# A change to a kernel

A Trainium2 kernel in raw Bass. Each change is traced through the code before it is run; then its result is given, and at the end why.

## The inputs

From the reference program:

~~~python
kernel_name = 'mk_lm_tower_d1_tok_ids1024_r4_27d7bc'
~~~

The reference program's inputs, by name, type and shape:

~~~text
x: int32 [16, 512]
L0_tok_emb_0: float32 [5000, 256]
L0_tok_proj_0: float32 [256, 256]
L0_tok_emb_1: float32 [5000, 64]
L0_tok_proj_1: float32 [256, 64]
L0_tok_emb_2: float32 [15000, 16]
L0_tok_proj_2: float32 [256, 16]
L0_tok_emb_3: float32 [7000, 4]
L0_tok_proj_3: float32 [256, 4]
L0_attn_ln1_w: float32 [256]
L0_attn_ln1_b: float32 [256]
L0_attn_Wqk: float32 [64, 256]
L0_attn_bqk: float32 [64]
L0_attn_Wv: float32 [512, 256]
L0_attn_bv: float32 [512]
L0_attn_Wg: float32 [512, 256]
L0_attn_bg: float32 [512]
L0_attn_Wo: float32 [256, 512]
L0_attn_bo: float32 [256]
L0_attn_ln2_w: float32 [256]
L0_attn_ln2_b: float32 [256]
L0_attn_gamma: float32 [4, 64]
L0_attn_beta: float32 [4, 64]
L0_attn_pos_emb: float32 [65]
L0_ffn_w_router: float32 [256]
L0_ffn_W1: float32 [256, 1024]
L0_ffn_b1: float32 [1024]
L0_ffn_W2: float32 [1024, 256]
L0_ffn_b2: float32 [256]
~~~

## The kernel

This version passes the check below. Parts that the changes do not touch are left out, as marked.

~~~python
from contextlib import ExitStack
import numpy as np
import concourse.bass as bass
from concourse import mybir
ALU = mybir.AluOpType
ACT = mybir.ActivationFunctionType
AX = mybir.AxisListType
F32 = mybir.dt.float32
F32R = mybir.dt.float32r
I32 = mybir.dt.int32
P = 128
BATCHES, SEQ = 16, 512
TILES = SEQ // P
# ... lines 14 to 17 left out
D, DC = 256, 2
QK, GROUP, MAX_REL = 64, 64, 32
H, HC = 512, 4
F, FC = 1024, 8
TOP = 256
EPS = 1e-5
# ... lines 24 to 31 left out
def build(nc, a, out):
    ctx = ExitStack()
    with ctx:
# ... lines 35 to 67 left out
        ln2w_all, ln2b_all, router_all = (all_rows[:, i, :] for i in range(3))
# ... lines 69 to 77 left out
        zT = pair("zT", [P, DC, SEQ])
        stats = [sb(f"stats{i}", [P, TILES, 6]) for i in range(3)]
        mv = [sb(f"mv{i}", [P, TILES, 2]) for i in range(3)]
# ... lines 81 to 84 left out
        gate = sb("gate", [P, HC, SEQ])
        qk_act = gate[:, 0:2, :]
        x2 = gate[:, 2:4, :].rearrange("p a (b d) -> p (a b) d", d=D)
        scaled = sb("scaled", [P, 2, SEQ])
        heads = sb("heads", [P, 2, SEQ])
        lk = sb("lk", [P, TILES, 2, QK], F32R)
        v = sb("v", [P, TILES, H])
        attnT = sb("attnT", [P, TILES, P])
        kv = [sb(name, [P, H], F32R) for name in ("kv_hi_hi", "kv_lo_hi")]
# ... lines 94 to 104 left out
        y_split = [x[:, :, :].rearrange("p c n -> p (c n)").rearrange("p (t d) -> p t d", d=D) for x in zT]
# ... lines 106 to 117 left out
        ps = ctx.enter_context(nc.psum_tensor("ps", [P, 8, 512], F32))
# ... lines 119 to 125 left out
        for name, per in dict(
            rowsT_ps=4, rows_hi=4, rows_lo=4, h_ps=2, h=2, h_plus=1,
            stat0=4, mv0=4, arg0=1, rstd0=1, shift0=1, stat1=4, mv1=4, arg1=1, rstd1=1,
            stat2=4, mv2=4, arg2=1, rstd2=1, shift2=1,
            z=4, zT_ps=4, zT_hi=2, zT_lo=2,
            qk_ps=1, qk=3, scaled=4, rope=6, lq_hi=3, lq_lo=1,
            v_ps=4, v=4, v_hi=4, v_lo=4, gate_ps=4, gate=4,
            lkT_ps=1, lk_hi=1, lk_lo=1, quad_ps=1, pre=2, attn=2,
            kv_ps=4, kv_hi=2, kv_lo=1, out_ps=4, prod=4, gated_hi=4, gated_lo=4,
            wo_ps=2, t2=4, h2=4, y=4, score=4, one_plus=1, base=4,
# ... lines 136 to 171 left out
        def after(eng, name, b, k=None):
            per = PER[name]
            k = per - 1 if k is None else k
            if isinstance(b, int) and b < 0:
                return
            eng.wait_ge(sems[name], b * per + (k + 1))
# ... lines 178 to 197 left out
        def done(ins, name):
            ins.then_inc(sems[name], 1)
# ... lines 200 to 211 left out
        def f32(ap):
            return ap.bitcast(F32)
        def mm3(eng, o, lhs, rhs, start, stop, shared=False):
            eng.matmul(o, lhs[0], rhs[0], start=start, stop=False, skip_group_check=shared)
            eng.matmul(o, lhs[1], rhs[0], start=False, stop=False, skip_group_check=shared)
            return eng.matmul(o, lhs[0], rhs[1], start=False, stop=stop, skip_group_check=shared)
        def both(p, f):
            return f(p[0]), f(p[1])
        def tok(t):
            return slice(P * t, P * t + P)
        def half(t):
            return slice(D * (t % 2), D * (t % 2) + D)
        raw_proj = gate[:, 0:2, :].rearrange("p a n -> p (a n)")[:, 0:EC * D].rearrange("p (c n) -> p c n", c=EC)
# ... lines 225 to 230 left out
        raw_1 = [x.rearrange("p (c n) -> p c n", c=1) for x in rec_half]
        raw_2 = [x.rearrange("p (c n) -> p c n", c=FC // 2) for x in rec_half]
        before = scaled[:, 0, 0:P]
        bv_raw = junk[0:1, :]
        first_row = {"v": heads[:, 0, :], "g": heads[:, 1, :], "qk": scaled[:, 1, 0:P]}
        bo_raw, b2_raw = (h_plus[0:1, i:i + 2, :].rearrange("p a n -> p (a n)") for i in (0, 2))
        SPLIT = dict(proj=1, qk=2, v=3, g=4, o=5, w1=7, w2=9)
# ... lines 238 to 243 stand in the diff
        def _(sp):
            sp.dma_start(ids[:, 0:BATCHES * TILES], a["ids"]).then_inc(s_ids, 16)
            sp.dma_start(raw_proj, a["w_proj"]).then_inc(s_stage["proj"], 16)
            sp.dma_start(early[:, :], a["early"]).then_inc(s_early, 16)
            sp.dma_start(before, a["before"]).then_inc(s_before, 16)
            sp.dma_start(pos_row[:, :], a["pos"]).then_inc(s_pos, 16)
            sp.dma_start(raw_qk, a["w_qk"]).then_inc(s_stage["qk"], 16)
# ... lines 251 to 290 left out
        def _(pool):
# ... lines 292 to 298 left out
            def gather(b, between=None):
# ... lines 300 to 305 left out
                if between:
                    between()
# ... lines 308 to 312 left out
            def root(i, b):
                after(pool, f"arg{i}", b)
                after(pool, ("z", "h2", "base")[i], b - 1)
                done(pool.tensor_tensor(rstd[i][:, :], arg[i][:, :], neg_half[:, :], ALU.pow), f"rstd{i}")
                if i != 1:
                    after(pool, f"rstd{i}", b)
                    done(pool.tensor_tensor(shift[i][:, :], neg_mean[i][:, :], rstd[i][:, :], ALU.mult), f"shift{i}")
                if i == 2:
                    after(pool, "base", b - 1)
# ... lines 322 to 327 stand in the diff
                                        ln2b_all.unsqueeze(1).to_broadcast([P, TILES, D]), ALU.add), "h_plus")
            def scatter(b):
                after(pool, "base", b)
                after(pool, "slot", b)
                after(pool, "weight", b)
                done(pool.tensor_copy(rec[:, :, TOKEN].bitcast(I32), token_rows[:, bass.ds(b * TILES, TILES)]), "token")
                after_apart(pool, ("token", b, 0))
# ... lines 335 to 356 left out
            def step(b, first=False, second=False, last=False):
                if not first:
                    root(2, b - 1)
                if not first and not second:
# ... lines 361 to 369 left out
                if last:
# ... lines 371 to 374 left out
            step(1, second=True)
            with pool.Fori(2, BATCHES - 1) as b:
                step(b)
            step(BATCHES - 1, last=True)
            root(2, BATCHES - 1)
            scatter(BATCHES - 1)
            put_final(BATCHES - 2)
            put_final(BATCHES - 1)
        @block.scalar
        def _(sc):
            def split_hi(k, w, raw):
                if k in ("qk", "v", "g"):
# ... lines 387 to 393 stand in the diff
                else:
                    after(sc, "h_ps", b, 0)
                done(sc.activation(rowsT[0][:, t % 2, :], ps[:, bank, 0:EC * P], ACT.Copy), "rows_hi")
            def switch_table(function):
                sc.activation(table_probe[:, 1:2], table_probe[:, 0:1], function)
            def take_h(b, p, bank=1):
                after(sc, "h_ps", b, p)
                after(sc, "z", b - 1)
                after(sc, "h_plus", b - 1)
                done(sc.activation(h[:, 2 * p:2 * p + 2, :], ps[:, bank, :].rearrange("p (t n) -> p t n", t=2),
                                   ACT.Copy, scale=float(D ** 0.5)), "h")
            def make_z(b, p):
                after(sc, "shift0", b)
                for t in (2 * p, 2 * p + 1):
                    item(sc, "zT_ps", b, t - 2)
                    done(sc.activation(z[:, t % 2, 1:D], h[:, t, 1:D], ACT.Identity, bias=shift[0][:, t:t + 1],
                                       scale=rstd[0][:, t:t + 1]), "z")
            def make_y(b, p):
                after(sc, "shift2", b)
                scattered(sc, b - 1)
                for t in (2 * p, 2 * p + 1):
                    done(sc.activation(y[:, t, :], x2[:, t, :], ACT.Identity, bias=shift[2][:, t:t + 1],
                                       scale=rstd[2][:, t:t + 1]), "y")
            def make_base(b):
# ... lines 418 to 420 left out
                for t in range(TILES):
                    done(sc.activation(base[:, t, :], x2[:, t, :], ACT.Identity, bias=shift[2][:, t:t + 1],
                                       scale=one_plus[:, t:t + 1]), "base")
            def zT_hi(b, p):
                after(sc, "zT_ps", b, 2 * p + 1)
                after(sc, "gate_ps", b - 1)
                done(sc.activation(
                    zT[0][:, :, D * p:D * p + D].rearrange("p c (t x) -> p t c x", x=P),
                    ps[:, p, :].rearrange("p (t c x) -> p t c x", t=2, c=DC), ACT.Copy), "zT_hi")
            def take_qk(b):
                after(sc, "qk_ps", b)
                after(sc, "gated_lo", b - 1)
                done(sc.activation(qk_act[:, 0, :], ps[:, 0, :], ACT.Silu, bias=b_qk), "qk")
                for here, there in ((slice(0, QK), slice(QK, P)), (slice(QK, P), slice(0, QK))):
                    done(sc.activation(qk_act[here, 1, :], ps[there, 0, :], ACT.Silu, bias=b_qk[there, :]), "qk")
# ... lines 436 to 440 left out
                    else:
                        after(sc, "rope", b, 2 if j else 0)
                    done(sc.activation(scaled[:, j, :], qk_act[:, j, :], ACT.Identity,
                                       bias=head_bias[:, 2 * p + j:2 * p + j + 1],
                                       scale=head_gain[:, 2 * p + j:2 * p + j + 1]), "scaled")
            def take_v(b, ts):
# ... lines 447 to 453 stand in the diff
                    after(sc, "scaled", b)
                else:
                    after(sc, "base", b - 1)
                done(sc.activation(gate[:, e, :], ps[:, e % 2, :], ACT.Silu, bias=b_g[:, e:e + 1]), "gate")
            def take_ys(b):
                after(sc, "ys_ps", b)
                done(sc.activation(ys[0][:, :, :], ps[:, 7, :].rearrange("p (c n) -> p c n", c=DC), ACT.Copy), "ys_hi")
            def gelu(b, g):
                after(sc, "ff1_ps", b, g)
                item(sc, "hid_lo", b, g - 2)
                for f in (2 * g, 2 * g + 1):
                    done(sc.activation(act[:, g % 2, TOP * (f % 2):TOP * (f % 2) + TOP], ps[:, 5 + 2 * (g % 2), half(f)],
                                       ACT.Gelu_apprx_tanh, bias=b_1[:, f:f + 1]), "act")
            def hid_hi(b, g):
                after(sc, "act", b, 2 * g + 1)
                after(sc, "ff2_ps", b - 1, g)
                done(sc.activation(hid[0][:, g, :], act[:, g % 2, :], ACT.Copy), "hid_hi")
            def take_lk(b):
                after(sc, "lkT_ps", b)
                after(sc, "kv_ps", b - 1)
                done(sc.activation(lk[:, :, 0, :], ps[:, 3, 0:TILES * QK].rearrange("p (t c) -> p t c", c=QK),
                                   ACT.Copy), "lk_hi")
            def v_hi(b, ts):
                for t in ts:
                    after(sc, "v", b, t)
                    after(sc, "wo_ps", b - 1)
                    done(sc.activation(v_split[0][:, t, :], v[:, t, :], ACT.Copy), "v_hi")
            def gated_hi(b, e):
                after(sc, "prod", b, e)
                after(sc, "kv_ps", b)
                done(sc.activation(gated[0][:, e, :], gate[:, e, :], ACT.Copy), "gated_hi")
            def lq_hi(b):
                after(sc, "rope", b, 2)
                after(sc, "out_ps", b - 1)
                for o in (lq[0][0:QK, :], lq[0][QK:P, :], lq[1][0:QK, :]):
                    done(sc.activation(o, heads[0:QK, 0, :], ACT.Copy), "lq_hi")
            def take_kv(b):
                after(sc, "kv_ps", b)
                after(sc, "out_ps", b - 1)
                done(sc.activation(kv[0][:, :], ps[:, 3, :], ACT.Copy), "kv_hi")
                done(sc.activation(kv[1][QK:P, :], ps[0:QK, 3, :], ACT.Copy), "kv_hi")
            def router_tanh(b):
                after(sc, "score", b)
                after(sc, "weight", b - 1)
                done(sc.activation(half_tanh[:, :], score[:, :], ACT.Tanh, scale=0.5 / SCORE_SCALE), "tanh")
            sc.wait_ge(s_pool_set, 5)
            split_hi("proj", w_proj, raw_proj)
            for t in range(TILES):
                rows_hi(0, t, FIRST_ROWS[t])
            for p in range(2):
                take_h(0, p, FIRST_H[p])
            switch_table(ACT.Silu)
            split_hi("qk", w_qk, raw_qk)
            make_z(0, 0)
            make_z(0, 1)
            zT_hi(0, 0)
            zT_hi(0, 1)
# ... lines 511 to 514 left out
            def step(b, first=False, second=False, last=False):
                more = not last
# ... lines 517 to 522 left out
                    make_y(b - 1, 1)
                scale_heads(b, 1)
                if first:
                    split_hi("o", w_o, raw_o)
                    sc.wait_ge(s_stage["w1"], 16 * DC)
                    for c in range(DC):
# ... lines 529 to 555 stand in the diff
                if more:
# ... lines 557 to 566 stand in the diff
                    return
                if first:
                    sc.wait_ge(s_stage["w2"], 16 * 2)
                    for i in range(2):
                        sc.activation(w_2[0][:, bass.ts(i, FC // 2), :], raw_2[i], ACT.Copy).then_inc(s_whi, 1)
# ... lines 572 to 588 stand in the diff
            step(0, first=True)
            step(1, second=True)
            with sc.Fori(2, BATCHES - 1) as b:
                step(b)
            step(BATCHES - 1, last=True)
            make_y(BATCHES - 1, 0)
# ... lines 595 to 597 left out
            sc.activation(y_split[0], y, ACT.Copy).then_inc(s_y_hi, 1)
            router_tanh(BATCHES - 1)
            make_base(BATCHES - 1)
            take_ys(BATCHES - 1)
            for g in range(FC // 2):
                gelu(BATCHES - 1, g)
                hid_hi(BATCHES - 1, g)
        @block.vector
        def _(ve):
# ... lines 607 to 639 left out
            def normal_stats(i, b, p, x):
                for t in (2 * p, 2 * p + 1):
                    done(ve.bn_stats(stats[i][:, t, :], x(t)), f"stat{i}")
                after_apart(ve, (f"stat{i}", b, 2 * p + 1))
                for t in (2 * p, 2 * p + 1):
                    done(ve.bn_aggr(mv[i][:, t, :], stats[i][:, t, :]), f"mv{i}")
            def root_arg(i, b, scale, add):
                after(ve, f"mv{i}", b)
                after(ve, f"rstd{i}", b - 1)
                if i != 1:
# ... lines 650 to 656 stand in the diff
            def h_stats(b, p):
                after(ve, "h", b, p)
                normal_stats(0, b, p, lambda t: h[:, t, :])
                if p == 1:
                    root_arg(0, b, 1.0 + EPS, EPS * EPS)
            def zT_lo(b, p):
                after(ve, "zT_hi", b, p)
                o = zT[1][:, :, D * p:D * p + D].rearrange("p c (t x) -> p t c x", x=P)
                hi = f32(zT[0][:, :, D * p:D * p + D]).rearrange("p c (t x) -> p t c x", x=P)
                done(ve.tensor_tensor(o, ps[:, p, :].rearrange("p (t c x) -> p t c x", t=2, c=DC), hi,
                                      ALU.subtract), "zT_lo")
# ... lines 668 to 676 left out
            def split_lq(b):
                after(ve, "lq_hi", b)
                done(ve.tensor_tensor(lq[1][QK:P, :], heads[0:QK, 0, :], f32(lq[0][0:QK, :]), ALU.subtract), "lq_lo")
            def take_ys(b):
                after(ve, "ys_hi", b)
                done(ve.tensor_tensor(ys[1][:, :, :], ps[:, 7, :].rearrange("p (c n) -> p c n", c=DC), f32(ys[0][:, :, :]),
                                      ALU.subtract), "ys_lo")
# ... lines 684 to 686 left out
            def split_v(b, ts):
                after(ve, "wo_ps", b - 1)
                for t in ts:
                    after(ve, "v_hi", b, t)
                    done(ve.tensor_tensor(v_split[1][:, t, :], v[:, t, :], f32(v_split[0][:, t, :]),
                                          ALU.subtract), "v_lo")
            def result(b):
                after(ve, "ff2_ps", b)
                sel_loaded(ve, b)
                final_put(ve, b - 1)
                for k in range(SLOT_TILES):
                    done(ve.scalar_tensor_tensor(final[:, k, :], ps[:, 6, half(k)], sel[:, k, WEIGHT:WEIGHT + 1],
                                                 sel[:, k, D:2 * D], ALU.mult, ALU.add), "final")
            def take_lk(b):
                after(ve, "lk_hi", b)
                done(ve.tensor_tensor(lk[:, :, 1, :], ps[:, 3, 0:TILES * QK].rearrange("p (t c) -> p t c", c=QK),
                                      f32(lk[:, :, 0, :]), ALU.subtract), "lk_lo")
            def take_quad(b):
                after(ve, "quad_ps", b)
                blocks = [slice(GROUP * g, GROUP * g + GROUP) for g in range(2)]
                for g, r in enumerate(blocks):
                    done(ve.scalar_tensor_tensor(
                        pre[r, :, :], ps[r, 2, :].rearrange("p (t x) -> p t x", x=P)[:, :, r], 1.0 / GROUP,
                        rel_bias[r, :].unsqueeze(1).to_broadcast([GROUP, TILES, GROUP]), ALU.mult, ALU.add), "pre")
            def mask_quad(b):
                after(ve, "out_ps", b - 1)
                blocks = [slice(GROUP * g, GROUP * g + GROUP) for g in range(2)]
                for g, r in enumerate(blocks):
                    after(ve, "pre", b, g)
# ... lines 716 to 727 stand in the diff
                after(ve, "wo_ps", b, p)
# ... lines 729 to 750 stand in the diff
                    after(ve, "y", b, t)
                    item(ve, "score", b, t - 2)
                    done(ve.scalar_tensor_tensor(junk[:, half(t)], y[:, t, :], SCORE_SCALE, router_all, ALU.mult, ALU.mult,
                                                 accum_out=score[:, t:t + 1]), "score")
            def count_higher(b, ts):
                after(ve, "srow_ps", b)
                after(ve, "slot", b - 1)
                for t in ts:
                    room = junk8[:, SEQ * t:SEQ * t + SEQ]
                    earlier = ties[:, SEQ - P - P * t:2 * SEQ - P - P * t]
                    done(ve.scalar_tensor_tensor(room, ps[:, 4, :], score[:, t:t + 1], earlier, ALU.subtract, ALU.is_gt,
                                                 accum_out=rank[:, t:t + 1]), "rank")
            def make_slot(b):
                after(ve, "rank", b)
                scattered(ve, b - 1)
                done(ve.tensor_copy(slot[:, :], rank[:, :]), "slot")
            def make_weight(b):
                after(ve, "tanh", b)
                scattered(ve, b - 1)
                done(ve.tensor_scalar(rec[:, :, WEIGHT], half_tanh[:, :], 0.5, 0.5, ALU.mult, ALU.add), "weight")
            ve.wait_ge(s_early, 16)
            ve.wait_ge(s_before, 16)
            ve.tensor_scalar(head_gain[0:QK, 2:4], head_gain[0:QK, 2:4], 1.0 / SEQ, None, ALU.mult).then_inc(s_set, 1)
            ve.tensor_scalar(head_bias[0:QK, 2:4], head_bias[0:QK, 2:4], 1.0 / SEQ, None, ALU.mult).then_inc(s_set, 1)
# ... lines 775 to 785 left out
            for t in range(TILES):
                rows_lo(0, t, FIRST_ROWS[t])
            h_stats(0, 0)
            h_stats(0, 1)
# ... lines 790 to 794 left out
            zT_lo(0, 0)
            zT_lo(0, 1)
# ... lines 797 to 801 left out
            ve.wait_ge(s_attn_set, 1)
            ve.wait_ge(s_rel, 16 * 2)
            def step(b, first=False, second=False, last=False):
                more = not last
                rope(b, 0)
                if first:
# ... lines 808 to 852 stand in the diff
                if last:
                    take_ys(b - 1)
                    wo_stats(b, 0)
                    wo_stats(b, 1)
                    split_hidden(b - 1, 0)
                    tail2(b, 0)
                    tail2(b, 1)
                    split_hidden(b - 1, 1)
                    split_hidden(b - 1, 2)
                    return
# ... lines 863 to 879 stand in the diff
                step(b)
            step(BATCHES - 1, last=True)
            scores(BATCHES - 1, 0)
            scores(BATCHES - 1, 1)
            split_hidden(BATCHES - 2, 3)
            ve.wait_ge(s_y_hi, 1)
            ve.tensor_tensor(y_split[1], y, f32(y_split[0]), ALU.subtract).then_inc(s_y_lo, 1)
            after(ve, "h_ps", BATCHES - 1)
            for t in range(TILES):
                count_higher(BATCHES - 1, (t,))
                after(ve, "rank", BATCHES - 1, t)
                ve.tensor_scalar(picks[t], slots, rank[:, t:t + 1], None, ALU.is_equal).then_inc(s_pick, 1)
            make_slot(BATCHES - 1)
            make_weight(BATCHES - 1)
            result(BATCHES - 2)
            take_ys(BATCHES - 1)
            for g in range(FC // 2):
                split_hidden(BATCHES - 1, g)
            result(BATCHES - 1)
        @block.tensor
        def _(pe):
            def bias_products(k):
# ... lines 902 to 905 left out
                if k == "g":
                    for e in range(HC):
                        for c in range(DC):
                            m = pe.matmul(ps[:, 4, e:e + 1], raw_g[:, c, tok(e)], ln1_b[:, c:c + 1],
                                          start=(c == 0), stop=(c == 1))
                if k == "v":
# ... lines 912 to 923 stand in the diff
            def embed_mm(b, t, bank=1):
                after(pe, "rows_lo", b, t)
                if t == 0:
                    after(pe, "gate", b - 1)
                if t == 2 and bank == 1:
                    after(pe, "h", b, 0)
                for c in range(EC):
                    m = mm3(pe, ps[:, bank, half(t)], both(rowsT, lambda x: x[:, t % 2, tok(c)]),
                            both(w_proj, lambda x: x[:, c, :]), c == 0, c == EC - 1)
                if t % 2:
                    done(m, "h_ps")
            def z_T(b, p):
                after(pe, "rows_lo", b)
                after(pe, "h", b)
                for t in (2 * p, 2 * p + 1):
                    after(pe, "z", b, t)
                    for c in range(DC):
                        m = pe.transpose(ps[:, t // 2, D * (t % 2) + P * c:D * (t % 2) + P * c + P],
                                         z[:, t % 2, tok(c)], ident)
                    done(m, "zT_ps")
            def qk(b):
                after(pe, "zT_lo", b)
                for c in range(DC):
                    m = mm3(pe, ps[:, 0, :], both(w_qk, lambda x: x[:, c, :]),
                            both(zT, lambda x: x[:, c, :]), c == 0, c == 1)
                done(m, "qk_ps")
            def vs(b, ts):
                after(pe, "prod", b - 1)
# ... lines 952 to 960 stand in the diff
                if e < 2:
                    after(pe, "qk", b)
                else:
                    after(pe, "gate", b, e - 2)
                for c in range(DC):
# ... lines 966 to 973 stand in the diff
                        m = pe.transpose(ps[:, 7, TOP * c + P * k:TOP * c + P * k + P], sel[:, k, tok(c)], ident)
                done(m, "ys_ps")
            def picked(b):
                pe.wait_ge(s_y_hi, 1)
                pe.wait_ge(s_y_lo, 1)
                after(pe, "act", b - 1)
                for c in range(DC):
                    for t in range(TILES):
                        pe.wait_ge(s_pick, t + 1)
                        for i in range(2):
                            m = pe.matmul(ps[:, 7, TOP * c:TOP * c + TOP], y_split[i][:, t, tok(c)], picks[t],
                                          start=(t == 0 and i == 0), stop=(t == TILES - 1 and i == 1))
                done(m, "ys_ps")
            def ff1(b, g):
# ... lines 988 to 992 left out
                for f in (2 * g, 2 * g + 1):
                    for c in range(DC):
                        m = mm3(pe, ps[:, 5 + 2 * (g % 2), half(f)], both(w_1, lambda x: x[:, c, tok(f)]),
                                both(ys, lambda x: x[:, c, :]), c == 0, c == 1)
                done(m, "ff1_ps")
            def ff2(b, gs):
                for g in gs:
                    after(pe, "hid_lo", b, g)
                    if g == 0:
                        after(pe, "final", b - 1)
                        pe.matmul(ps[:, 6, :], ones[:, :], b2_rows[:, :], start=True, stop=False, skip_group_check=True)
                    for f in (2 * g, 2 * g + 1):
                        for k in range(SLOT_TILES):
                            slots = slice(TOP * (f % 2) + P * k, TOP * (f % 2) + P * k + P)
                            for i, j in ((0, 0), (1, 0), (0, 1)):
                                m = pe.matmul(ps[:, 6, half(k)], hid[i][:, g, slots], w_2[j][:, f, :],
                                              start=False, stop=(f == FC - 1 and j == 1),
                                              skip_group_check=True)
                    done(m, "ff2_ps")
            def quad(b):
                after(pe, "rope", b)
                after(pe, "v", b)
                for t in range(TILES):
                    m = pe.matmul(ps[:, 2, tok(t)], heads[QK:P, 1, tok(t)], heads[QK:P, 0, tok(t)],
                                  start=True, stop=True)
                done(m, "quad_ps")
                for t in range(TILES):
                    m = pe.transpose(ps[:, 3, QK * t:QK * t + QK], heads[0:QK, 1, tok(t)], ident[0:QK, 0:QK])
                done(m, "lkT_ps")
            def kvs(b):
                after(pe, "lk_lo", b)
                for t in range(TILES):
                    after(pe, "v_lo", b, t)
                    pe.matmul(ps[:, 3, :], lk[:, t, :, :], v_split[0][:, t, :], start=(t == 0), stop=(t == TILES - 1),
                              skip_group_check=True)
                    m = pe.matmul(ps[0:QK, 3, :], lk[:, t, 0, :], v_split[1][:, t, :], start=False,
                                  stop=(t == TILES - 1), skip_group_check=True)
                    done(m, "kv_ps")
            def outs(b, e):
                bank = 2 if e % 2 == 0 else 4
# ... lines 1033 to 1038 stand in the diff
                if e >= 2:
                    after(pe, "prod", b, e - 2)
                for i in range(2):
                    pe.matmul(ps[:, bank, :], kv[i][:, tok(e)], lq[i][:, :], start=(i == 0), stop=False,
                              skip_group_check=True)
                for t in range(TILES):
                    m = pe.matmul(ps[:, bank, tok(t)], v[:, t, tok(e)], attnT[:, t, :],
                                  start=False, stop=True, skip_group_check=True)
                done(m, "out_ps")
            def project(b, p):
                after(pe, "gated_lo", b)
                pe.matmul(ps[:, 3 + p, :], ones[:, :], bo_rows[:, :], start=True, stop=False, skip_group_check=True)
                for t in (2 * p, 2 * p + 1):
                    for e in range(HC):
                        m = mm3(pe, ps[:, 3 + t // 2, half(t)], both(gated, lambda x: x[:, e, tok(t)]),
                                both(w_o, lambda x: x[:, e, :]), False, e == HC - 1, shared=True)
                    if t % 2:
                        done(m, "wo_ps")
            def score_row(b):
                after(pe, "score", b)
                after(pe, "t2", b)
                for t in range(TILES):
                    m = pe.transpose(ps[:, 4, tok(t)], score[:, t:t + 1].to_broadcast([P, P]), ident)
                done(m, "srow_ps")
# ... lines 1063 to 1067 left out
            for t in range(TILES):
                rows_T(0, t, FIRST_ROWS[t])
# ... lines 1070 to 1074 left out
            embed_mm(0, 0, FIRST_H[0])
            embed_mm(0, 1, FIRST_H[0])
            bias_products("qk")
            embed_mm(0, 2, FIRST_H[1])
            embed_mm(0, 3, FIRST_H[1])
            bias_products("g")
            bias_products("v")
            z_T(0, 0)
            z_T(0, 1)
            pe.wait_ge(s_wlo, SPLIT["qk"])
            def step(b, first=False, second=False, last=False):
                more = not last
                qk(b)
                if first:
                    pe.wait_ge(s_set, 9)
# ... lines 1090 to 1126 stand in the diff
                    for g in (1, 2, 3):
# ... lines 1128 to 1137 stand in the diff
                if first:
# ... lines 1139 to 1151 stand in the diff
                    ff2(b - 1, (0,))
            step(0, first=True)
            step(1, second=True)
            with pe.Fori(2, BATCHES - 1) as b:
                step(b)
            step(BATCHES - 1, last=True)
            score_row(BATCHES - 1)
            ff2(BATCHES - 2, (2, 3))
# ... lines 1160 to 1162 left out
            ff2(BATCHES - 1, range(FC // 2))
def constants():
    half = QK // 2
    inv = (np.float32(10000.0) ** (-np.arange(half, dtype=np.float32) / np.float32(half))).astype(np.float32)
# ... lines 1167 to 1175 left out
def kernel(**inputs):
# ... lines 1177 to 1191 left out
    def swap(x):
        return np.concatenate([x[QK // 2:], x[:QK // 2]])
# ... lines 1194 to 1241 left out
~~~

## The check

Each version is built for the chip and then run in the instruction-level simulator with its race detector on. The run must end, and the outputs must be finite and agree with the reference within bounds. A version can fail by a data race, a semaphore race, a deadlock, NaN or inf, wrong values, a read of memory that it has not written, or a refusal by the build. The simulator fills memory that was never written with NaN and refuses most reads of bytes that still belong to an earlier tile.

## Change 1, to the kernel above

~~~diff
--- before.py
+++ after.py
@@ -238,6 +238,7 @@
         SCALED = dict(qk=DC, v=2 * DC + 1, g=3 * DC + 1)
         N_CONST = 16 * 5
         FIRST_ROWS, FIRST_H = (0, 5, 6, 7), (1, 2)
+        ROWS_BANK, V_BANK = (7, 0, 7, 0), (2, 3, 5, 7)
         WARMING = 16
         block = ctx.enter_context(nc.Block())
         @block.sync
@@ -322,6 +323,7 @@
                     done(pool.tensor_tensor(one_plus[:, :], rstd[2][:, :], one[:, :], ALU.add), "one_plus")
             def add_ln2b(b):
                 after(pool, "rope", b)
+                after(pool, "v_lo", b)
                 after(pool, "h", b)
                 after(pool, "h2", b - 1)
                 done(pool.tensor_tensor(h_plus[:, :, :], h[:, :, :],
@@ -387,7 +389,8 @@
                     sc.wait_ge(s_scaled, SCALED[k])
                 sc.wait_ge(s_stage[k], 16)
                 sc.activation(w[0][:, :, :], raw, ACT.Copy).then_inc(s_whi, 1)
-            def rows_hi(b, t, bank=0):
+            def rows_hi(b, t, bank=None):
+                bank = ROWS_BANK[t] if bank is None else bank
                 after(sc, "rowsT_ps", b, t)
                 if t < 2:
                     after(sc, "h_ps", b - 1)
@@ -447,7 +450,7 @@
                 for t in ts:
                     after(sc, "v_ps", b, t)
                     after(sc, "out_ps", b - 1)
-                    done(sc.activation(v[:, t, :], ps[:, 2 + t % 2, :], ACT.Silu), "v")
+                    done(sc.activation(v[:, t, :], ps[:, V_BANK[t], :], ACT.Silu), "v")
             def take_gate(b, e):
                 after(sc, "gate_ps", b, e)
                 if e < 2:
@@ -529,27 +532,27 @@
                         sc.activation(w_1[0][:, c:c + 1, :], raw_1[c], ACT.Copy).then_inc(s_whi, 1)
                 take_v(b, (2, 3))
                 v_hi(b, (2, 3))
+                take_gate(b, 0)
                 lq_hi(b)
-                take_gate(b, 0)
                 take_gate(b, 1)
+                take_lk(b)
                 if not first:
                     router_tanh(b - 1)
                     make_base(b - 1)
-                take_lk(b)
+                if more:
+                    rows_hi(b + 1, 0)
                 take_gate(b, 2)
                 take_gate(b, 3)
                 if more:
-                    rows_hi(b + 1, 0)
+                    rows_hi(b + 1, 1)
                 take_kv(b)
+                gated_hi(b, 0)
+                if more:
+                    take_h(b + 1, 0)
+                    rows_hi(b + 1, 2)
+                gated_hi(b, 1)
                 if not first:
                     switch_table(ACT.Gelu_apprx_tanh)
-                if more:
-                    rows_hi(b + 1, 1)
-                gated_hi(b, 0)
-                if more:
-                    rows_hi(b + 1, 2)
-                    take_h(b + 1, 0)
-                gated_hi(b, 1)
                 if more:
                     rows_hi(b + 1, 3)
                 gated_hi(b, 2)
@@ -557,10 +560,10 @@
                     if not first:
                         take_ys(b - 1)
                     take_h(b + 1, 1)
+                    gated_hi(b, 3)
                 if last:
                     take_ys(b - 1)
-                gated_hi(b, 3)
-                if last:
+                    gated_hi(b, 3)
                     for g in range(FC // 2):
                         gelu(b - 1, g)
                         hid_hi(b - 1, g)
@@ -572,17 +575,18 @@
                 if not first:
                     gelu(b - 1, 0)
                     hid_hi(b - 1, 0)
+                    gelu(b - 1, 1)
                 make_z(b + 1, 0)
                 if not first:
-                    gelu(b - 1, 1)
                     hid_hi(b - 1, 1)
                 zT_hi(b + 1, 0)
-                make_z(b + 1, 1)
                 if not first:
                     gelu(b - 1, 2)
                     hid_hi(b - 1, 2)
+                make_z(b + 1, 1)
+                zT_hi(b + 1, 1)
+                if not first:
                     gelu(b - 1, 3)
-                zT_hi(b + 1, 1)
                 switch_table(ACT.Silu)
                 if not first:
                     hid_hi(b - 1, 3)
@@ -650,7 +654,8 @@
                     after(ve, f"shift{i}", b - 1)
                     ve.tensor_scalar(neg_mean[i][:, :], mv[i][:, :, 0], -1.0, None, ALU.mult)
                 done(ve.tensor_scalar(arg[i][:, :], mv[i][:, :, 1], scale, add, ALU.mult, ALU.add), f"arg{i}")
-            def rows_lo(b, t, bank=0):
+            def rows_lo(b, t, bank=None):
+                bank = ROWS_BANK[t] if bank is None else bank
                 after(ve, "rows_hi", b, t)
                 done(ve.tensor_tensor(rowsT[1][:, t % 2, :], ps[:, bank, 0:EC * P], f32(rowsT[0][:, t % 2, :]),
                                       ALU.subtract), "rows_lo")
@@ -716,12 +721,13 @@
                     done(ve.scalar_tensor_tensor(attnT[r, :, r], pre[r, :, :], 0.0, pre[r, :, :],
                                                  ALU.max, ALU.mult), "attn")
             def split_kv(b):
-                after(ve, "kv_hi", b)
+                after(ve, "kv_hi", b, 0)
                 done(ve.tensor_tensor(kv[1][0:QK, :], ps[0:QK, 3, :], f32(kv[0][0:QK, :]), ALU.subtract), "kv_lo")
-            def take_out(b, e):
+            def gate_out(b, e):
                 after(ve, "out_ps", b, e)
                 after(ve, "gate", b, e)
                 done(ve.tensor_tensor(gate[:, e, :], ps[:, 2 if e % 2 == 0 else 4, :], gate[:, e, :], ALU.mult), "prod")
+            def split_gated(b, e):
                 after(ve, "gated_hi", b, e)
                 done(ve.tensor_tensor(gated[1][:, e, :], gate[:, e, :], f32(gated[0][:, e, :]), ALU.subtract), "gated_lo")
             def wo_stats(b, p):
@@ -729,22 +735,21 @@
                 normal_stats(1, b, p, lambda t: ps[:, 3 + p, half(t)])
                 if p == 1:
                     root_arg(1, b, 1.0, EPS)
-            def tail2(b, p, between=None):
+            def tail2(b, p, pairs=1):
                 after(ve, "rstd1", b)
                 after(ve, "h_plus", b)
-                for t in (2 * p, 2 * p + 1):
-                    done(ve.scalar_tensor_tensor(x2[:, t, :], ps[:, 3 + p, half(t)], mv[1][:, t, 0:1], ln2w_all,
+                for t in range(2 * p, 2 * p + 2 * pairs):
+                    done(ve.scalar_tensor_tensor(x2[:, t, :], ps[:, 3 + t // 2, half(t)], mv[1][:, t, 0:1], ln2w_all,
                                                  ALU.subtract, ALU.mult), "t2")
-                for t in (2 * p, 2 * p + 1):
+                for t in range(2 * p, 2 * p + 2 * pairs):
                     after(ve, "t2", b, t)
                     done(ve.scalar_tensor_tensor(x2[:, t, :], x2[:, t, :], rstd[1][:, t:t + 1], h_plus[:, t, :],
                                                  ALU.mult, ALU.add), "h2")
-                if between:
-                    between()
-                after(ve, "h2", b, 2 * p + 1)
-                normal_stats(2, b, p, lambda t: x2[:, t, :])
-                if p == 1:
-                    root_arg(2, b, 1.0, EPS)
+                for q in range(p, p + pairs):
+                    after(ve, "h2", b, 2 * q + 1)
+                    normal_stats(2, b, q, lambda t: x2[:, t, :])
+                    if q == 1:
+                        root_arg(2, b, 1.0, EPS)
             def scores(b, p):
                 after(ve, "tanh", b - 1)
                 for t in (2 * p, 2 * p + 1):
@@ -808,45 +813,53 @@
                     split_row(bo_rows, bo_raw, 2)
                     split_row(b2_rows, b2_raw, 4)
                     split_lo("o", w_o, raw_o)
-                split_v(b, (0, 1))
+                split_v(b, (0,))
                 if not first:
                     scores(b - 1, 0)
+                split_v(b, (1,))
+                if not first:
                     scores(b - 1, 1)
+                if not first and not second:
+                    result(b - 2)
                 rope(b, 1)
                 if first:
                     for c in range(DC):
                         split_half_lo("w1", c, both(w_1, lambda x: x[:, c:c + 1, :]), raw_1[c])
-                if not first and not second:
-                    result(b - 2)
-                split_v(b, (2, 3))
+                split_v(b, (2,))
+                if not first:
+                    count_higher(b - 1, (0,))
+                split_v(b, (3,))
+                if not first:
+                    count_higher(b - 1, (1, 2, 3))
+                    make_weight(b - 1)
+                    make_slot(b - 1)
+                take_lk(b)
+                take_quad(b)
                 split_lq(b)
-                take_quad(b)
-                if not first:
-                    count_higher(b - 1, (0, 1))
-                take_lk(b)
-                if not first:
-                    count_higher(b - 1, (2, 3))
-                    make_slot(b - 1)
-                    make_weight(b - 1)
                 if more:
                     rows_lo(b + 1, 0)
                 mask_quad(b)
+                if more:
+                    rows_lo(b + 1, 1)
                 split_kv(b)
-                if more:
-                    rows_lo(b + 1, 1)
-                take_out(b, 0)
+                gate_out(b, 0)
+                gate_out(b, 1)
+                split_gated(b, 0)
                 if more:
                     rows_lo(b + 1, 2)
-                take_out(b, 1)
+                gate_out(b, 2)
+                if more:
+                    h_stats(b + 1, 0)
+                split_gated(b, 1)
                 if more:
                     rows_lo(b + 1, 3)
-                    h_stats(b + 1, 0)
-                take_out(b, 2)
-                if more:
-                    if not first:
-                        take_ys(b - 1)
+                gate_out(b, 3)
+                if more and not first:
+                    take_ys(b - 1)
+                split_gated(b, 2)
+                if more:
                     h_stats(b + 1, 1)
-                take_out(b, 3)
+                split_gated(b, 3)
                 if first:
                     for i in range(2):
                         split_half_lo("w2", i, both(w_2, lambda x: x[:, bass.ts(i, FC // 2), :]), raw_2[i])
@@ -863,17 +876,16 @@
                 if not first:
                     split_hidden(b - 1, 0)
                 wo_stats(b, 0)
+                zT_lo(b + 1, 0)
                 if not first:
                     split_hidden(b - 1, 1)
-                zT_lo(b + 1, 0)
                 wo_stats(b, 1)
                 if not first:
                     split_hidden(b - 1, 2)
                 zT_lo(b + 1, 1)
-                tail2(b, 0)
+                tail2(b, 0, pairs=2)
                 if not first:
                     split_hidden(b - 1, 3)
-                tail2(b, 1)
             step(0, first=True)
             step(1, second=True)
             with ve.Fori(2, BATCHES - 1) as b:
@@ -912,12 +924,16 @@
                     for c in range(DC):
                         m = pe.matmul(ps[0:1, 5, :], ln1_b[:, c:c + 1], raw_v[:, c, :], start=(c == 0), stop=(c == 1))
                 m.then_inc(s_raw_used, 1)
-            def rows_T(b, t, bank=0):
+            def rows_T(b, t, bank=None):
                 pe.wait_ge(gathered[t], (b + 1) * 16)
-                if t == 0:
-                    after(pe, "gate", b - 1, 2)
-                elif bank == 0:
-                    after(pe, "rows_lo", b, t - 1)
+                if bank is None:
+                    bank = ROWS_BANK[t]
+                    if t == 0:
+                        after(pe, "v", b - 1)
+                    elif t == 1:
+                        after(pe, "gate", b - 1, 2)
+                    else:
+                        after(pe, "rows_lo", b, t - 2)
                 for c in range(EC):
                     m = pe.transpose(ps[:, bank, tok(c)], rows[:, t, tok(c)], ident)
                 done(m, "rowsT_ps")
@@ -952,9 +968,9 @@
                 after(pe, "t2", b - 1, 1)
                 for t in ts:
                     if t >= 2:
-                        after(pe, "v", b, t - 2)
+                        after(pe, "act", b - 2, 2 * t + 1)
                     for c in range(DC):
-                        m = mm3(pe, ps[:, 2 + t % 2, :], both(zT, lambda x: x[:, c, tok(t)]),
+                        m = mm3(pe, ps[:, V_BANK[t], :], both(zT, lambda x: x[:, c, tok(t)]),
                                 both(w_v, lambda x: x[:, c, :]), c == 0, c == 1)
                     done(m, "v_ps")
             def gates(b, e):
@@ -966,8 +982,10 @@
                     m = mm3(pe, ps[:, e % 2, :], both(w_g, lambda x: x[:, c, tok(e)]),
                             both(zT, lambda x: x[:, c, :]), c == 0, c == 1)
                 done(m, "gate_ps")
-            def selected_T(b):
+            def selected_T(b, more=True):
                 sel_loaded(pe, b)
+                if more:
+                    after(pe, "rows_lo", b + 2, 2)
                 after(pe, "act", b - 1)
                 for c in range(DC):
                     for k in range(SLOT_TILES):
@@ -1033,6 +1051,7 @@
                 if e == 1:
                     after(pe, "rank", b - 1)
                 if e == 0:
+                    after(pe, "kv_hi", b)
                     after(pe, "kv_lo", b)
                     after(pe, "lq_lo", b)
                     after(pe, "attn", b)
@@ -1090,37 +1109,38 @@
                     pe.wait_ge(s_wlo, SPLIT["v"])
                 vs(b, (0, 1))
                 if not first and not second:
-                    ff2(b - 2, (1,))
+                    ff2(b - 2, (1, 2))
                 if first:
                     pe.wait_ge(s_wlo, SPLIT["g"])
-                vs(b, (2, 3))
+                vs(b, (2,))
                 if not first and not second:
-                    ff2(b - 2, (2, 3))
+                    ff2(b - 2, (3,))
+                vs(b, (3,))
                 gates(b, 0)
                 gates(b, 1)
+                if not first:
+                    score_row(b - 1)
                 quad(b)
-                if not first:
-                    score_row(b - 1)
                 gates(b, 2)
+                if more:
+                    rows_T(b + 1, 0)
                 gates(b, 3)
-                if more:
-                    rows_T(b + 1, 0)
                 kvs(b)
                 if more:
+                    rows_T(b + 1, 1)
                     embed_mm(b + 1, 0)
-                    rows_T(b + 1, 1)
+                    rows_T(b + 1, 2)
+                    embed_mm(b + 1, 1)
                 outs(b, 0)
-                if more:
-                    embed_mm(b + 1, 1)
-                    rows_T(b + 1, 2)
                 outs(b, 1)
                 if more:
-                    embed_mm(b + 1, 2)
                     rows_T(b + 1, 3)
                 outs(b, 2)
+                if more:
+                    embed_mm(b + 1, 2)
+                outs(b, 3)
                 if last:
-                    outs(b, 3)
-                    selected_T(b - 1)
+                    selected_T(b - 1, more=False)
                     ff1(b - 1, 0)
                     project(b, 0)
                     project(b, 1)
@@ -1128,10 +1148,9 @@
                         ff1(b - 1, g)
                     ff2(b - 1, (0, 1))
                     return
+                if not first:
+                    selected_T(b - 1)
                 embed_mm(b + 1, 3)
-                if not first:
-                    selected_T(b - 1)
-                outs(b, 3)
                 if not first:
                     ff1(b - 1, 0)
                     ff1(b - 1, 1)
@@ -1139,13 +1158,13 @@
                     pe.wait_ge(s_wlo, SPLIT["o"])
                     pe.wait_ge(s_bias, 6)
                 project(b, 0)
+                z_T(b + 1, 0)
                 if not first:
                     ff1(b - 1, 2)
-                z_T(b + 1, 0)
                 project(b, 1)
+                z_T(b + 1, 1)
                 if not first:
                     ff1(b - 1, 3)
-                z_T(b + 1, 1)
                 if second:
                     pe.wait_ge(s_wlo, SPLIT["w2"])
                 if not first:
~~~

### Trace

1. The hunks in the diff's order.
 - Constants: `ROWS_BANK=(7,0,7,0)` and `V_BANK=(2,3,5,7)`.
 - Pool `add_ln2b`: adds a wait on `v_lo`.
 - ScalarE `rows_hi` and `take_v`: new banks.
 - ScalarE step: `lq_hi` before gate 0, `take_lk` before the tanh, and rows, `take_h` and `gated_hi` reordered; `gelu(b-1,1)` moves before `make_z`.
 - VectorE `rows_lo`: new bank. `split_kv` waits `kv_hi` index 0 only. `take_out` becomes `gate_out` and `split_gated`. `tail2` gains `pairs`. The step is reordered.
 - PE `rows_T`: new waits. `vs` waits `act`. `selected_T` waits `rows_lo`. `outs` waits `kv_hi`. The step is reordered.

2. Bank 7 over a middle trip, b=5. PE order is `vs(5,3)`, `rows_T(6,0)`, `rows_T(6,2)`, `selected_T(4)`, `ff1(4,1)`, `ff1(4,3)`.
 - `vs(5,3)` waits `after(pe, "act", b - 2, 2 * t + 1)`, which is `act(3,7)`: both reads of `gelu(3,3)`.
 - `rows_T(6,0)` waits all of `v(5)`.
 - `rows_T(6,2)` waits `rows_lo(6,0)`, and that follows `rows_hi(6,0)`.
 - `selected_T(4)` waits `rows_lo(6,2)`, since b+2 is 6, and `act(3)`.
 Closed. In trip 15, `more=False`: the last bank 7 user is `vs(15,3)`, and `quad(15)` has waited `v(15)`.

3. Bank 5. `vs(5,2)` waits `act(3,5)`, the last read by `gelu(3,2)`. `ff1(4,0)` follows `quad(5)`, which waited `v(5)`. For trips 0 and 1 the `act` index is negative and `after` returns. In trip 0 the earlier rows in banks 5 and 7 were read before `embed_mm(0,3)`. The bias product also writes bank 5; its reader is left out, although `pe.wait_ge(s_wlo, SPLIT["v"])` stands before `vs`. In trip 1, bank 5 last held `v(0,2)`, waited by `quad(0)`. No visible fault.

4. Bank 0. `rows_T(6,1)` waits `gate(5,2)`, the reader of `gates(5,2)`. `rows_T(6,3)` waits `rows_lo(6,1)`. `z_T(6,0)` waits all `rows_lo(6)`. Bank 1 passes from `gate(5,3)` to `embed_mm(6,0)` through `after(pe, "gate", b - 1)`. Closed.

5. Slots of `rowsT`. `rows_hi(6,2)` and `rows_hi(6,3)` wait `h_ps(6,0)`, posted after `embed_mm(6,1)`, so both slots are free. PE issues `rows_T(6,2)` before `embed_mm(6,1)`, but that transpose writes only bank 7. Closed.

6. Can the middle of the step deadlock? DVE stops at `count_higher(4,(0,))` for `srow_ps(4)`. PE reaches `score_row` through `vs(5,3)` and gates 0 and 1 without any `v_lo`. `quad` needs rope and v, both earlier on their engines. `make_weight` needs `tanh(4)`, which ScalarE issues after `take_lk(5)`; that needs only `lkT_ps(5)` and the old `kv_ps`. DVE's own `take_lk` comes afterward. No cycle.

7. Later: `rows_hi(6,1)` needs PE past `kvs`, which needs `lk_lo` and `v_lo`; both precede on DVE. `outs(5,0)` needs `kv_hi`, `kv_lo`, `lq_lo`, `attn`, all issued before `gate_out(5,0)`. `take_h(6,0)` needs `h_plus(5)`, which needs `v_lo(5)`, already posted. `gated_hi(5,1)` needs `prod(5,1)`; `outs(5,1)` needs only `rank(4)`. `outs(5,3)` needs `prod(5,1)`. Closed.

8. Does `selected_T(4)` before `embed_mm(6,3)` deadlock through the `sel` load? The old streams already put `take_ys` before `h_stats(b + 1, 1)` and before `take_h(b + 1, 1)`, so the load cannot depend on `h(6,1)` or `arg0(6)`, or the passing version would hang. Closed by that argument.

9. End of step: `z_T(6,0)` precedes `ff1(4,2)`. Its z comes from `make_z(6,0)` after `gelu(4,1)`, whose `ff1` precedes `project`. `gelu(4,2)` waits `hid_lo(4,0)` and `ff1(4,2)`, both reachable. `z_T(6,1)` takes z after `gelu(4,2)`. `gelu(4,3)` waits `hid_lo(4,1)`, which DVE makes after `zT_lo(6,0)`. `split_hidden(4,3)` follows `tail2`. No cycle.

10. `tail2(pairs=2)` writes t2 for t=0..3, then h2 for t=0..3, through `ps[:, 3 + t // 2, ...]`. Counts stay in t order, so `after(pe, "t2", b - 1, 1)` still covers the bank 3 reads. The last trip uses pairs=1 with the same indices. Closed.

11. Now `split_kv`. ScalarE `take_kv` issues two instructions: `kv[0][:, :] <- ps[:, 3, :]` and then `kv[1][QK:P, :] <- ps[0:QK, 3, :]`, each adding one to `kv_hi`, whose per is 2. At b=5 the old wait was for 12. The new `after(ve, "kv_hi", b, 0)` waits for 11, the first only. DVE then reads `ps[0:QK, 3, :]`. Is the data right? Yes: `kv[0][0:QK]` is complete at 11, and DVE writes `kv[1][0:QK]`, disjoint from ScalarE's half. PE's full wait in `outs` covers the operands.

12. Are the two bank accesses ordered? ScalarE's second instruction reads bank 3, partitions 0 to 63, and posts 12. DVE needs only 11 to read the same bank and the same two quadrants. No other wait in `split_kv` or before it on DVE implies 12: `rows_lo(b + 1, 1)` depends on `rows_hi`, issued before `take_kv`. The reads can therefore overlap from trip 0 on. The Trainium skill (PSUM) states that two different engines on one bank and quadrant collide, a ScalarE read with a VectorE read included, and that colliding readers mostly get wrong data.

13. Do other changed pairs do this? `rows_lo(t)` waits `rows_hi(t)`, `lk_lo` waits the only `lk_hi`, `zT_lo(p)` waits `zT_hi(p)`, and `ys_lo` waits `ys_hi`. Each reads after ScalarE's sole read of that bank. Only `split_kv` leaves a ScalarE read of the same bank outstanding.

14. Weighing. Banks, slots and wait cycles close in the printed lines. The one unordered pair is bank 3 between the second `kv_hi` read and `kv_lo`. It changes no bytes in a plain read/write race model, so a detector blind to two reads would let it pass. Under the bank rule it is a conflict. The forecast is a bank conflict at `split_kv`, with substantial doubt over whether read against read is reported.

Verdict before the run: it fails with a data race (chance of passing: 50 in 100).

### Result

The version failed with a data race.

~~~text
PsumBankConflict: PSUM bank conflict (core 0): DVE READ(ps) and the earlier Activation READ(ps) both use PSUM bank 3, partitions 0-31, and nothing orders them: the earlier instruction is Activation instruction #47 and engine DVE is only synchronized with Activation instructions through #46.
Prior Instruction I-575 : ACT Activation out=[dt.float32r@kv_lo_hi_set+32768:[[512, 64], [1, 512]]] in=[dt.float32@ps_set+1536:[[4096, 64], [1, 512]], 0, 1, 0] func=ActivationFunctionType.Copy  update:S[s_kv_hi]++1
Current Instruction I-1372 : DVE TensorTensor wait:S[s_kv_hi]>=1 out=[dt.float32r@kv_lo_hi_set:[[512, 64], [1, 512]]] in=[dt.float32@ps_set+1536:[[4096, 64], [1, 512]], dt.float32@kv_hi_hi_set:[[512, 64], [1, 512]]] op=AluOpType.subtract  update:S[s_kv_lo]++1
~~~

## Trying a fix

Steps 11 and 12 found this. DVE instruction I-1372 waits for s_kv_hi at 1, while ScalarE's I-575, Activation instruction #47, still reads ps bank 3; DVE is ordered only through #46. The repair must make `split_kv` wait for both `kv_hi` counts, as before the change.

~~~diff
--- before.py
+++ after.py
@@ -722,5 +722,5 @@
                                                  ALU.max, ALU.mult), "attn")
             def split_kv(b):
-                after(ve, "kv_hi", b, 0)
+                after(ve, "kv_hi", b)
                 done(ve.tensor_tensor(kv[1][0:QK, :], ps[0:QK, 3, :], f32(kv[0][0:QK, :]), ALU.subtract), "kv_lo")
             def gate_out(b, e):
~~~

With per 2, the wait becomes 2 in trip 0 and 12 at b=5, so ScalarE's second bank 3 read is complete before DVE reads. ScalarE issues both instructions of `take_kv` back to back behind the same waits, so no cycle is added. Step 13 found no other pair of this kind. What remains is a second fault hidden behind the first, in the moved banks or in left-out lines such as the `sel` load. Chance of passing: 83 in 100.

The patched version passed the check.

The pass confirms that the full wait in `split_kv` closes the conflict and that no second fault which this check reports was behind it; the patched version was not run on a chip. The patch cures the fault and gives up the narrowed wait: DVE no longer overlaps the second copy. "The repair must make `split_kv` wait for both" is too strong: taking that copy's read off bank 3 would also do. The added `kv_hi` wait in `outs` is now implied by `kv_lo`.

## Why change 1 failed

The deciding rule is that two engines must not access one PSUM bank and quadrant unordered, reads included. It comes from the message and from the Trainium skill's PSUM page. In the passing kernel the full wait `after(ve, "kv_hi", b)` protected this pair.

A chip would be harmed if the reads overlapped: the page reports `PSUM_COLLISION` for such readers. This kernel's overlap on a chip is not run.

The trace in hindsight. The forecast was right, by the real cause; steps 11 and 12 decided it. One item of step 1 is false: it says `lq_hi` goes before gate 0, but the diff moves `take_gate(b, 0)` ahead of `lq_hi(b)`, which stood first in the passing kernel. The forecast does not rest on that order. The result settles the doubt in step 14: this checker does report read against read. Step 3 left the reader of the bias product in bank 5 to omitted lines, and step 8 closed the `sel` load by inference from the passing order. The patched version passes with both unchanged, in the simulator only. The trace named no second fault.

To carry over. When a wait is narrowed to the first of several increments, check whether the later producer instructions still read or write the same PSUM bank and quadrant as the waiting engine, even if their outputs are disjoint and all accesses are reads.
